# A change to a kernel

A Trainium2 kernel in Tile for eight cores. Each change is traced through the code before it is run; then its result is given, and at the end why.

## The inputs

From the reference program:

~~~python
kernel_name = 'mk_adj_ffn_d1_adj_r2_a5049e'
~~~

The reference program's inputs, by name, type and shape, before any split over the cores:

~~~text
x: bfloat16 [10000, 128]
adj: bfloat16 [10000, 10000]
L0_gnn_item_feat: bfloat16 [10000, 128]
L0_gnn_W_item: bfloat16 [128, 128]
L0_gnn_b_item: bfloat16 [128]
L0_gnn_W_user: bfloat16 [128, 128]
L0_gnn_b_user: bfloat16 [128]
L0_ffn_gate_w: bfloat16 [128, 8]
L0_ffn_gate_b: bfloat16 [8]
L0_ffn_W1: bfloat16 [8, 128, 256]
L0_ffn_b1: bfloat16 [8, 256]
L0_ffn_W2: bfloat16 [8, 256, 128]
L0_ffn_b2: bfloat16 [8, 128]
~~~

## The kernel

This version passes the check below.

~~~python
from concourse import bass, mybir
from concourse.kernels.custom_comms.operand import get_peer_info
from concourse.libnrt import ArmIdentity, PhysicalAddress
BF = mybir.dt.bfloat16
F32 = mybir.dt.float32
U32 = mybir.dt.uint32
ALU = mybir.AluOpType
ACT = mybir.ActivationFunctionType
ET = mybir.EngineType
NBLK = 10
ROWS = 1250
QC = 2500
NB = 40
FS = 320
FO = 32
NCH = 4
CB = NB // NCH
RANKS = list(range(8))
GROUPS = [(0, 4), (4, 7), (7, 9), (9, 10)]
PHYS = {ArmIdentity(k, n=128).logical: k for k in range(128)}
def route(logical):
    return get_peer_info(PhysicalAddress.from_phys(PHYS[logical]), PhysicalAddress.from_phys(PHYS[logical - logical % 8]))
def input_shard_spec():
    ax = ("core_a", "core_b", "hbm")
    return {"x": (ax, None), "adj": (ax, None)}
def kernel(tc, ins, outs):
    nc = tc.nc
    adj, x, feat = ins["adj"], ins["x"], ins["L0_gnn_item_feat"]
    out = outs[0]
    with (
        tc.sbuf_pool(name="const", bufs=1) as cp,
        tc.sbuf_pool(name="tr", bufs=2) as tp,
        tc.sbuf_pool(name="work", bufs=3) as wp,
        tc.sbuf_pool(name="work2", bufs=2) as wp2,
        tc.psum_pool(name="pagg", bufs=2) as pagg,
        tc.psum_pool(name="pmisc", bufs=1) as pm,
        tc.psum_pool(name="ph", bufs=2) as ph,
    ):
        nat = [cp.tile([128, 4, 4, 640], BF, name=f"nat{i}") for i in range(3)]
        F = cp.tile([128, NB, FS], BF, name="F")
        xs = cp.tile([128, NBLK, 128], BF, name="xs")
        w1 = cp.tile([128, 8, 256], BF, name="w1")
        w2 = cp.tile([128, 8, 2, 128], BF, name="w2")
        every = [cp.tile([128, 8, b - a, 128], BF, name=f"every{a}") for a, b in GROUPS]
        def ob(blk):
            i, (a, _) = next((i, g) for i, g in enumerate(GROUPS) if g[0] <= blk < g[1])
            return every[i][:, 0, blk - a, :]
        xnT = cp.tile([128, NBLK, 128], BF, name="xnT")
        mv1 = cp.tile([128, NBLK, 2], F32, name="mv1")
        rs1 = cp.tile([128, NBLK], F32, name="rs1")
        b1 = cp.tile([128, 2, 8], F32, name="b1")
        sa = [cp.tile([128, 131], BF, name=f"sa{i}") for i in range(2)]
        cwp = [cp.tile([128, 128], BF, name=f"cwp{i}") for i in range(2)]
        ys = [pm.tile([128, 4, 128], F32, name=f"y{i}") for i in range(2)]
        y = lambda e: ys[e % 2][:, e // 2 % 4, :]
        bank = lambda name: pm.tile([128, 512], F32, name=name)
        W = lambda name, shape, dt=F32: wp.tile(shape, dt, name=name)
        def load_adj(blk, ch):
            n = nat[blk % 3]
            c0 = ch * CB * 64
            w = min(CB * 64, QC - c0)
            for g in range(4):
                col = g * QC + c0
                if blk < 9:
                    nc.sync.dma_start(
                        out=n[g * 32:g * 32 + 32, ch, :, :w],
                        in_=adj[:1152, col:col + w].rearrange("(r j b) c -> b j r c", j=32, b=9)[blk])
                else:
                    base = adj[1152:, col:col + w]
                    nc.sync.dma_start(
                        out=n[g * 32:g * 32 + 26, ch, :, :w],
                        in_=bass.AP(base.tensor, base.offset, [[10000, 26], [24 * 10000, 4], [1, w]]))
            if blk == 3:
                nc.sync.dma_start(out=w2[:, 2 * ch:2 * ch + 2],
                                  in_=ins["L0_ffn_W2"][2 * ch:2 * ch + 2].rearrange("e (p k) d -> p e k d", k=2))
        def load_feat(ch):
            b0 = ch * CB
            b1_ = min(b0 + CB, NB - 1)
            for g in range(4):
                src = feat[g * QC:(g + 1) * QC, :]
                nc.sync.dma_start(
                    out=F[g * 32:g * 32 + 32, b0:b1_, FO:FO + 256],
                    in_=src[b0 * 64:b1_ * 64, :].rearrange("(b i q) c -> i b (q c)", i=32, q=2))
                if ch == NCH - 1:
                    nc.sync.dma_start(
                        out=F[g * 32:g * 32 + 2, NB - 1, FO:FO + 256],
                        in_=src[39 * 64:, :].rearrange("(i q) c -> i (q c)", q=2))
        def small(name, shape, src):
            t = cp.tile(shape, BF, name=name)
            nc.gpsimd.dma_start(out=t[:], in_=src)
            return t
        Ts, Ps = {}, {}
        def transpose_unit(blk, ch):
            if ch == 0:
                Ts[blk] = tp.tile([128, NB, 4, 32], U32, name="T")
            n = nat[blk % 3][:].bitcast(U32)
            nc.vector.transpose(
                out=Ts[blk][:, ch * CB:(ch + 1) * CB].rearrange("p b r j -> p r b j"),
                in_=n[:, ch, :, :].rearrange("p r (b i) -> p r b i", i=32))
        def stream_unit(blk, b0, n_):
            if b0 == 0:
                Ps[blk] = pagg.tile([128, 512], F32, name="P")
            Tb = Ts[blk][:].rearrange("p b r j -> p b (r j)").bitcast(BF).rearrange("p b (u q) -> p b u q", q=2)
            for b in range(b0, b0 + n_):
                for q in range(2):
                    nc.tensor.matmul(
                        Ps[blk][:, q:q + 129], lhsT=Tb[:, b, :, q], rhs=F[:, b, FO - 1 + q * 129:FO - 1 + q * 129 + 129],
                        start=(b == 0 and q == 0), stop=(b == NB - 1 and q == 1), skip_group_check=True)
        prologue = tc.manual_schedule(engines={ET.PE, ET.DVE, ET.Activation, ET.Pool, ET.SP})
        prologue.__enter__()
        nc.vector.memset(F[:, NB - 1, :], 0.0)
        nc.vector.memset(F[:, :, FO - 1:FO], 1.0)
        nc.vector.memset(F[:, :, FO + 256:FO + 257], 1.0)
        warm = cp.tile([1, 8], F32, name="warm")
        nc.vector.memset(warm[:], 0.0)
        nc.scalar.activation(out=warm[:], in_=warm[:], func=ACT.Gelu)
        wi_n = cp.tile([128, 128], BF, name="wi_n")
        wu_n = cp.tile([128, 128], BF, name="wu_n")
        for ch in range(NCH):
            load_adj(0, ch)
            load_feat(ch)
            if ch == 0:
                nc.sync.dma_start(out=xs[:, :9, :], in_=x[:1152, :].rearrange("(p b) c -> p b c", b=9))
            if ch == 1:
                nc.sync.dma_start(out=wi_n[:], in_=ins["L0_gnn_W_item"][:, :])
                nc.sync.dma_start(out=wu_n[:], in_=ins["L0_gnn_W_user"][:, :])
        ones = cp.tile([128, 128], F32, name="ones")
        nc.vector.memset(ones[:], 1.0)
        nc.vector.memset(xs[:, 9, :], 0.0)
        wi_p = cp.tile([128, 2, 128], BF, name="wi_p")
        nc.vector.memset(wi_p[:], 0.0)
        gb8 = cp.tile([128, 8], BF, name="gb8")
        nc.vector.memset(gb8[:], 0.0)
        b2 = cp.tile([128, 128], BF, name="b2")
        nc.vector.memset(b2[:], 0.0)
        b1n = cp.tile([128, 256], BF, name="b1n")
        nc.vector.memset(b1n[:], 0.0)
        mhalf = cp.tile([128, NBLK], F32, name="mhalf")
        nc.vector.memset(mhalf[:], -0.5)
        nc.gpsimd.memset(nat[0][:, 3, :, QC - 1920:], 0.0)
        ident = cp.tile([128, 128], F32, name="ident")
        nc.gpsimd.affine_select(out=ident[:], in_=ones[:], pattern=[[-1, 128]], base=0,
                                channel_multiplier=1, compare_op=ALU.is_equal, fill=0.0)
        identb = cp.tile([128, 128], BF, name="identb")
        nc.scalar.copy(out=identb[:], in_=ident[:])
        row = lambda e: identb[:, e:e + 1].broadcast_to([128, 128])
        for r in range(4):
            nc.gpsimd.dma_start(out=xs[r * 32:r * 32 + 26, 9, :], in_=x[1152 + r * 24:1152 + r * 24 + 26, :])
        nc.gpsimd.dma_start(out=b1n[0:8, :], in_=ins["L0_ffn_b1"][:, :])
        nc.gpsimd.dma_start(out=wi_p[:, 0, 0:1], in_=ins["L0_gnn_b_item"][:, None])
        nc.gpsimd.dma_start(out=wi_p[:, 1, 126:127], in_=ins["L0_gnn_b_item"][:, None])
        nc.gpsimd.dma_start(out=wi_p[:, 1, 127:128], in_=ins["L0_gnn_b_user"][:, None])
        nc.gpsimd.dma_start(out=gb8[0:1, :], in_=ins["L0_ffn_gate_b"][None, :])
        gw_b = small("gw_b", [128, 8], ins["L0_ffn_gate_w"][:, :])
        nc.gpsimd.dma_start(out=b2[0:8, :], in_=ins["L0_ffn_b2"][:, :])
        for t in sa:
            nc.gpsimd.memset(t[:, 130:131], 1.0)
        for t in cwp:
            nc.gpsimd.memset(t[:], 0.0)
        for i in (1, 2):
            nc.gpsimd.memset(nat[i][:, 3, :, QC - 1920:], 0.0)
        wiT = cp.tile([128, 2, 128], BF, name="wiT")
        wuT = cp.tile([128, 128], BF, name="wuT")
        gw = cp.tile([128, 8], BF, name="gw")
        iota = cp.tile([128, 8], F32, name="iota")
        for ch in range(NCH):
            load_adj(1, ch)
        for ch in range(NCH):
            load_adj(2, ch)
            nc.sync.dma_start(out=w1[:, 2 * ch:2 * ch + 2], in_=ins["L0_ffn_W1"][2 * ch:2 * ch + 2].rearrange("e d h -> d e h"))
        def ln_stats(b0, b1_):
            for blk in range(b0, b1_):
                st = wp.tile([128, 6], F32, name="st1")
                nc.vector.bn_stats(out=st[:], in_=xs[:, blk, :])
                nc.vector.bn_aggr(out=mv1[:, blk, :], in_=st[:])
        def ln_x():
            for blk in range(NBLK):
                nc.vector.tensor_scalar(out=ob(blk), in0=xs[:, blk, :], scalar1=mv1[:, blk, 0:1],
                                        scalar2=rs1[:, blk:blk + 1], op0=ALU.subtract, op1=ALU.mult)
        def ln_xT(b0, b1_):
            ptb = bank("C")[:].bitcast(BF)
            for blk in range(b0, b1_):
                nc.tensor.transpose(ptb[:, (blk - b0) * 128:(blk - b0 + 1) * 128], ob(blk), identb[:])
            nc.scalar.copy(out=xnT[:, b0:b1_, :], in_=ptb[:, :(b1_ - b0) * 128])
        def setup_weights():
            ptb = bank("A")[:].bitcast(BF)
            nc.scalar.copy(out=wi_p[:, 0, 1:128], in_=wi_n[:, 0:127])
            nc.scalar.copy(out=wi_p[:, 1, 125:126], in_=wi_n[:, 127:128])
            for k in range(2):
                nc.tensor.transpose(ptb[:, k * 128:k * 128 + 128], wi_p[:, k, :], identb[:])
            nc.tensor.transpose(ptb[:, 256:384], wu_n[:], identb[:])
            for k in range(2):
                nc.tensor.transpose(ptb[:, 384 + 128 * k:512 + 128 * k], b1nv[:, k, :], identb[:])
            nc.scalar.copy(out=wiT[:].rearrange("p k c -> p (k c)"), in_=ptb[:, 0:256])
            nc.scalar.copy(out=wuT[:], in_=ptb[:, 256:384])
            nc.scalar.copy(out=b1[:], in_=ptb[:, 384:640].rearrange("p (k e) -> p k e", k=2)[:, :, 0:8])
            nc.scalar.mul(out=gb8[:], in_=gb8[:], mul=0.5)
            nc.scalar.mul(out=gw[:], in_=gw_b[:], mul=0.5)
        def rstd_x():
            nc.gpsimd.tensor_scalar(out=rs1[:], in0=mv1[:, :, 1], scalar1=1e-5, scalar2=None, op0=ALU.add)
            nc.gpsimd.tensor_tensor(out=rs1[:], in0=rs1[:], in1=mhalf[:], op=ALU.pow)
            for e in range(8):
                nc.gpsimd.memset(iota[:, e:e + 1], float(e))
        def prologue_step(g):
            if g == 0:
                ln_x()
            if g == 2:
                setup_weights()
            if g in (5, 6, 7):
                ln_xT((g - 5) * 4, min((g - 4) * 4, NBLK))
        b1nv = b1n[:].rearrange("e (p k) -> e k p", k=2)
        transpose_unit(0, 0)
        ln_stats(0, 8)
        transpose_unit(0, 1)
        ln_stats(8, 10)
        rstd_x()
        load_adj(3, 0)
        load_adj(3, 1)
        prologue.__exit__(None, None, None)
        w1v = w1[:].rearrange("d e (p k) -> d e k p", k=2)
        class Post:
            def __init__(self, blk):
                self.blk = blk
            def sums_out(self):
                nc.scalar.copy(out=sa[self.blk % 2][:, 0:130], in_=Ps[self.blk][:, 0:130])
            def sums_T(self):
                ptb = bank("A")[:].bitcast(BF)
                nc.tensor.transpose(ptb[:, 0:128], sa[self.blk % 2][:, 0:128], identb[:])
                nc.tensor.transpose(ptb[:, 128:256], sa[self.blk % 2][:, 3:131], identb[:])
                self.aT = W("aT", [128, 2, 128], BF)
                nc.scalar.copy(out=self.aT[:].rearrange("p k c -> p (k c)"), in_=ptb[:, 0:256])
            def gnn(self):
                self.p2 = bank("A")
                p2 = self.p2[:, 0:128]
                nc.tensor.matmul(p2, lhsT=xnT[:, self.blk, :], rhs=wuT[:], start=True, stop=False)
                for k in range(2):
                    nc.tensor.matmul(p2, lhsT=self.aT[:, k, :], rhs=wiT[:, k, :], start=False, stop=(k == 1))
            def resid(self):
                self.x1 = W("x1", [128, 128])
                nc.vector.scalar_tensor_tensor(out=self.x1[:], in0=self.p2[:, 0:128], scalar=0.0, in1=xs[:, self.blk, :],
                                               op0=ALU.max, op1=ALU.add)
            def stats(self):
                self.st = W("st", [128, 6])
                nc.vector.bn_stats(out=self.st[:], in_=self.x1[:])
            def aggr(self):
                self.mv = W("mv", [128, 2])
                nc.vector.bn_aggr(out=self.mv[:], in_=self.st[:])
            def rstd(self):
                self.rs = W("rs", [128, 1])
                nc.gpsimd.tensor_scalar(out=self.rs[:], in0=self.mv[:, 1:2], scalar1=1e-5, scalar2=None, op0=ALU.add)
                nc.gpsimd.tensor_tensor(out=self.rs[:], in0=self.rs[:], in1=mhalf[:, 0:1], op=ALU.pow)
            def norm(self):
                nm = W("nm", [128, 1])
                nc.gpsimd.tensor_scalar(out=nm[:], in0=self.mv[:, 0:1], scalar1=self.rs[:], scalar2=-1.0, op0=ALU.mult, op1=ALU.mult)
                self.xn = W("xn", [128, 128])
                nc.scalar.activation(out=self.xn[:], in_=self.x1[:], func=ACT.Identity, bias=nm[:], scale=self.rs[:])
            def norm_dve(self):
                self.xn = W("xn", [128, 128])
                nc.vector.tensor_scalar(out=self.xn[:], in0=self.x1[:], scalar1=self.mv[:, 0:1], scalar2=self.rs[:],
                                        op0=ALU.subtract, op1=ALU.mult)
            def norm_T(self, fast=False, at="A"):
                p3 = bank(at)
                nc.tensor.transpose(p3[:, 0:128], self.xn[:], ident[:])
                self.nTb = W("nTb", [128, 128], BF)
                self.lo = W("lo", [128, 128], BF)
                if fast:
                    nc.vector.tensor_copy(out=self.nTb[:], in_=p3[:, 0:128])
                    nc.vector.tensor_sub(out=self.lo[:], in0=p3[:, 0:128], in1=self.nTb[:])
                else:
                    nT = W("nT", [128, 128])
                    nc.scalar.copy(out=nT[:], in_=p3[:, 0:128])
                    nc.gpsimd.tensor_copy(out=self.nTb[:], in_=nT[:])
                    nc.gpsimd.tensor_sub(out=self.lo[:], in0=nT[:], in1=self.nTb[:])
            def gate(self, at="C"):
                self.p4 = bank(at)
                nc.tensor.matmul(self.p4[:, 0:8], lhsT=row(0), rhs=gb8[:], start=True, stop=False)
                nc.tensor.matmul(self.p4[:, 0:8], lhsT=self.nTb[:], rhs=gw[:], start=False, stop=False)
                nc.tensor.matmul(self.p4[:, 0:8], lhsT=self.lo[:], rhs=gw[:], start=False, stop=True)
            def top(self):
                self.mx = W("mx", [128, 8])
                nc.vector.max(out=self.mx[:], in_=self.p4[:, 0:8])
            def top_i(self):
                self.ix = W("ix", [128, 8], U32)
                nc.vector.max_index(out=self.ix[:], in_max=self.mx[:], in_values=self.p4[:, 0:8])
            def tanh(self):
                self.th = W("th", [128, 8])
                nc.scalar.activation(out=self.th[:], in_=self.p4[:, 0:8], func=ACT.Tanh, scale=-1.0, bias=self.mx[:, 0:1])
            def mask(self, eng=None):
                eng = eng or nc.gpsimd
                ixf = W("ixf", [128, 2])
                eng.tensor_copy(out=ixf[:], in_=self.ix[:, 0:2])
                m0 = W("m0", [128, 8])
                eng.tensor_scalar(out=m0[:], in0=iota[:], scalar1=ixf[:, 0:1], scalar2=None, op0=ALU.is_equal)
                self.m = W("m1", [128, 8])
                eng.tensor_scalar(out=self.m[:], in0=iota[:], scalar1=ixf[:, 1:2], scalar2=None, op0=ALU.is_equal)
                eng.tensor_add(out=self.m[:], in0=self.m[:], in1=m0[:])
            def den(self):
                self.de = W("de", [128, 8])
                nc.vector.tensor_scalar(out=self.de[:], in0=self.th[:], scalar1=1.0, scalar2=None, op0=ALU.add)
            def den_r(self):
                nc.vector.reciprocal(out=self.de[:], in_=self.de[:])
            def exps(self):
                self.sm = W("sm", [128, 1])
                self.ex = W("ex", [128, 8])
                nc.vector.scalar_tensor_tensor(out=self.ex[:], in0=self.th[:], scalar=1.0, in1=self.de[:],
                                               op0=ALU.subtract, op1=ALU.mult, accum_out=self.sm[:])
            def sum_r(self):
                nc.vector.reciprocal(out=self.sm[:], in_=self.sm[:])
            def weights(self):
                self.cw = W("cw", [128, 8])
                nc.vector.scalar_tensor_tensor(out=self.cw[:], in0=self.ex[:], scalar=self.sm[:], in1=self.m[:],
                                               op0=ALU.mult, op1=ALU.mult)
            def weights_b(self, eng=None):
                (eng or nc.gpsimd).tensor_copy(out=cwp[self.blk % 2][:, 0:8], in_=self.cw[:])
            def weights_T(self, fast=False):
                ptb = bank("C")[:].bitcast(BF)
                nc.tensor.transpose(ptb[:, 0:128], cwp[self.blk % 2][:], identb[:])
                self.cT = W("cT", [128, 128], BF)
                if fast:
                    nc.vector.tensor_copy(out=self.cT[:], in_=ptb[:, 0:128])
                else:
                    nc.scalar.copy(out=self.cT[:], in_=ptb[:, 0:128])
            def bias2(self):
                self.p6 = bank("C")
                nc.tensor.matmul(self.p6[:, 0:128], lhsT=self.cT[:], rhs=b2[:], start=True, stop=True)
            def resid2(self):
                self.w = W("w", [128, 128])
                nc.vector.tensor_add(out=self.w[:], in0=self.p6[:, 0:128], in1=self.x1[:])
            def ffn1(self, e, at=None):
                if e == 0:
                    self.h1 = (tp if at else wp2).tile([128, 16, 128], BF, name=at or "h1")
                hp = ph.tile([128, 4, 128], F32, name="hp")
                for k in range(2):
                    nc.tensor.matmul(hp[:, k, :], lhsT=w1v[:, e, k, :], rhs=self.nTb[:], start=True, stop=True)
                for k in range(2):
                    nc.scalar.activation(out=self.h1[:, 2 * e + k, :], in_=hp[:, k, :], func=ACT.Gelu, bias=b1[:, k, e:e + 1])
            def ffn1_bias(self, c4):
                hp = ph.tile([128, 4, 128], F32, name="hp")
                for k in range(4):
                    nc.tensor.matmul(hp[:, k, :], lhsT=b1nv[:, k % 2, :], rhs=row(c4 * 2 + k // 2),
                                     start=(k == 0), stop=False, skip_group_check=True)
                return hp
            def ffn1_pair(self, c4, hp):
                if c4 == 0:
                    self.h1 = tp.tile([128, 16, 128], BF, name="T")
                for k in range(4):
                    nc.tensor.matmul(hp[:, k, :], lhsT=w1v[:, c4 * 2 + k // 2, k % 2, :], rhs=self.nTb[:],
                                     start=False, stop=True, skip_group_check=True)
                nc.scalar.activation(out=self.h1[:, c4 * 4:c4 * 4 + 4, :], in_=hp[:], func=ACT.Gelu)
            def ffn2(self, e, y=y, bias=False):
                if bias:
                    nc.tensor.matmul(y(e), lhsT=row(e), rhs=b2[:], start=True, stop=False)
                for k in range(2):
                    nc.tensor.matmul(y(e), lhsT=self.h1[:, 2 * e + k, :], rhs=w2[:, e, k, :],
                                     start=(k == 0 and not bias), stop=(k == 1))
            def scale(self, e):
                self.z = wp2.tile([128, 128], F32, name=f"z{e % 4}")
                nc.scalar.activation(out=self.z[:], in_=y(e), func=ACT.Identity, scale=self.cw[:, e:e + 1])
                self.zs = getattr(self, "zs", []) + [self.z]
            def add(self, e):
                nc.gpsimd.tensor_add(out=self.zs[e][:], in0=self.zs[e][:], in1=self.zs[e - 1][:])
            def finish(self, to=None):
                nc.gpsimd.tensor_add(out=ob(self.blk), in0=self.zs[7][:], in1=(to or self.w)[:])
            def acc(self, e, y=y):
                if e == 1:
                    self.v = W("v", [128, 128])
                    nc.vector.tensor_scalar(out=self.v[:], in0=y(e), scalar1=self.cw[:, e:e + 1], scalar2=None, op0=ALU.mult)
                else:
                    t = self.v if e % 2 else self.acc_to
                    first = self.acc_from if e == 0 else t
                    nc.vector.scalar_tensor_tensor(out=t[:], in0=y(e), scalar=self.cw[:, e:e + 1], in1=first[:],
                                                   op0=ALU.mult, op1=ALU.add)
                if e == 7:
                    nc.vector.tensor_add(out=ob(self.blk), in0=self.v[:], in1=self.acc_to[:])
            def op(self, o, part):
                if part == 0:
                    if 18 <= o < 26: self.scale(o - 18)
                    if 20 <= o < 27: self.add(o - 19)
                    if o == 27: self.finish()
                if part == 1:
                    if o == 0: self.sums_out()
                    if o == 1: self.sums_T()
                    if o == 2: self.gnn()
                    if o == 3: self.resid()
                    if o == 4: self.stats()
                    if o == 5:
                        self.aggr()
                        self.rstd()
                    if o == 7: self.norm()
                    if o == 8: self.norm_T()
                    if o == 9: self.gate()
                    if o == 10: self.top()
                    if o == 11:
                        self.top_i()
                        self.tanh()
                    if o == 12:
                        self.mask()
                        self.den()
                    if o == 13: self.den_r()
                    if o == 14: self.exps()
                    if o == 15: self.sum_r()
                    if o == 16:
                        self.weights()
                        self.weights_b()
                    if o == 20: self.weights_T()
                    if o == 21: self.bias2()
                    if o == 22: self.resid2()
                if part == 2:
                    if 10 <= o < 18: self.ffn1(o - 10)
                    if 17 <= o < 25: self.ffn2(o - 17)
        def send(i):
            for arm in tc.SwitchCoreId([ET.Pool], n=128):
                r = arm.logical % 8
                if r:
                    to = route(arm.logical)
                    cc.remote_dma(every[i][:, r], every[i][:, 0], remote_sem=cc.sems[i], pid=to.peer_pid,
                                  routing_id=to.peer_routing_id, dma_engine_mask=to.peer_dma_mask)
                else:
                    cc.wait_entry_barrier(synchronizes=[every[i][:, 0]])
        def store(i):
            b0, b1_ = GROUPS[i]
            ranks = out[:, :].rearrange("(r i) c -> r i c", r=8)
            for arm in tc.SwitchCoreId([ET.Pool, ET.SP], n=128):
                if arm.logical % 8 == 0:
                    n = sum(route(arm.logical + q).peer_dma_mask.bit_count() for q in RANKS[1:])
                    cc.wait_inc(cc.sems[i], n, acquire=[every[i][:, 1:]])
                    if b1_ <= 9:
                        nc.sync.dma_start(
                            out=ranks[:, :1152].rearrange("r (p b) c -> p r b c", b=9)[:, :, b0:b1_],
                            in_=every[i][:])
                    else:
                        for g in range(4):
                            n_ = 24 if g < 3 else 26
                            nc.sync.dma_start(
                                out=ranks[:, 1152 + 24 * g:1152 + 24 * g + n_].rearrange("r j c -> j r c"),
                                in_=every[i][g * 32:g * 32 + n_, :, 0, :])
        posts = [Post(b) for b in range(NBLK)]
        with (
            tc.collective(replica_groups=[RANKS], shared_outs=[t[:] for t in every], sems=len(GROUPS)) as cc,
            tc.manual_schedule(engines={ET.PE, ET.DVE, ET.Activation, ET.Pool, ET.SP}),
        ):
            ahead = 1
            for g in range(8 * NBLK):
                k, sl = divmod(g, 8)
                def post(part):
                    for b in range(max(k - 4, 0), k):
                        posts[b].op(g - 8 * (b + 1), part)
                post(0)
                post(2)
                stream_unit(k, sl * 5, 5)
                if g % 2 == 0:
                    while ahead < min(g // 2 + (1 if g >= 8 else 2), NCH * NBLK - 1):
                        ahead += 1
                        n, ch = divmod(ahead, NCH)
                        transpose_unit(n, ch)
                        if n + 3 < NBLK:
                            load_adj(n + 3, ch)
                if g < 8:
                    prologue_step(g)
                post(1)
                if g == 60:
                    send(0)
                if g == 72:
                    store(0)
            p6, p7, p8, p9 = posts[6:]
            def pair(p, c4):
                p.ffn1_pair(c4, p.ffn1_bias(c4))
            p9.sums_out()
            p9.sums_T()
            p8.norm_T(fast=True, at="C")
            p6.ffn2(7)
            p7.ffn1(6)
            p6.scale(6)
            p7.weights()
            p7.weights_b()
            p7.ffn1(7)
            p6.scale(7)
            p9.gnn()
            p9.resid()
            p9.stats()
            p9.aggr()
            p9.rstd()
            p6.add(5)
            p6.add(6)
            p6.add(7)
            p6.finish()
            send(1)
            p8.gate()
            p8.top()
            p8.top_i()
            p8.ffn1(0, "T")
            p8.tanh()
            p8.ffn1(1, "T")
            p8.mask(nc.vector)
            for e in range(4):
                p7.ffn2(e)
            p8.ffn1(2)
            p8.ffn1(3)
            p9.norm_dve()
            p8.den()
            p8.den_r()
            p9.norm_T(fast=True)
            p7.scale(0)
            p7.scale(1)
            p7.add(1)
            p8.exps()
            p8.sum_r()
            p8.weights()
            pair(p8, 2)
            pair(p9, 0)
            p9.gate(at="A")
            y8 = [pagg.tile([128, 4, 128], F32, name="P") for _ in range(2)]
            y8 = (lambda t: lambda e: t[e // 4][:, e % 4, :])(y8)
            for e in range(4):
                p8.ffn2(e, y8, bias=True)
            p8.acc_from, p8.acc_to = p8.x1, W("w", [128, 128])
            p8.acc(0, y8)
            p8.acc(1, y8)
            p9.top()
            p9.top_i()
            p9.tanh()
            p7.scale(2)
            p7.scale(3)
            p7.add(2)
            p7.add(3)
            pair(p8, 3)
            for e in range(4, 8):
                p7.ffn2(e)
            p7.weights_T()
            p8.acc(2, y8)
            p9.mask(nc.vector)
            p8.acc(3, y8)
            pair(p9, 1)
            p9.den()
            p7.scale(4)
            p7.scale(5)
            p7.add(4)
            p7.add(5)
            p9.den_r()
            for e in range(4, 8):
                p8.ffn2(e, y8, bias=True)
            pair(p9, 2)
            p7.bias2()
            p9.exps()
            p8.acc(4, y8)
            p9.sum_r()
            p8.acc(5, y8)
            p9.weights()
            p7.scale(6)
            p7.scale(7)
            p7.add(6)
            p7.add(7)
            p7.resid2()
            p7.finish()
            p8.acc(6, y8)
            p8.acc(7, y8)
            send(2)
            y9 = [bank("C")[:].rearrange("p (k c) -> p k c", c=128), bank("A")[:].rearrange("p (k c) -> p k c", c=128), *ys]
            y9 = (lambda t: lambda e: t[e // 2][:, e % 2, :])(y9)
            for e in range(4):
                p9.ffn2(e, y9, bias=True)
            pair(p9, 3)
            p9.acc_from, p9.acc_to = p9.x1, W("w", [128, 128])
            for e in range(4, 8):
                p9.ffn2(e, y9, bias=True)
            for e in range(8):
                p9.acc(e, y9)
            send(3)
            for i in (1, 2, 3):
                store(i)
~~~

## The check

Each version is built for the chip and then run in the instruction-level simulator with its race detector on. The run must end, and the outputs must be finite and agree with the reference within bounds. A version can fail by a data race, a semaphore race, a deadlock, NaN or inf, wrong values, a read of memory that it has not written, or a refusal by the build. The simulator fills memory that was never written with NaN and refuses most reads of bytes that still belong to an earlier tile. Tile gives a tile its slot at its first write; tiles of one tag take their slots in the order in which the code first writes them, while other ready work may be reordered; a deadlock over slots is found when the kernel is built.

## Change 1, to the kernel above

~~~diff
--- before.py
+++ after.py
@@ -388,23 +388,23 @@
                         self.rstd()
                     if o == 7: self.norm()
                     if o == 8: self.norm_T()
-                    if o == 9: self.gate()
-                    if o == 10: self.top()
-                    if o == 11:
+                    if o == 10: self.gate()
+                    if o == 11: self.top()
+                    if o == 12:
                         self.top_i()
                         self.tanh()
-                    if o == 12:
+                    if o == 13:
                         self.mask()
                         self.den()
-                    if o == 13: self.den_r()
-                    if o == 14: self.exps()
-                    if o == 15: self.sum_r()
-                    if o == 16:
+                    if o == 14: self.den_r()
+                    if o == 15: self.exps()
+                    if o == 16: self.sum_r()
+                    if o == 17:
                         self.weights()
                         self.weights_b()
-                    if o == 20: self.weights_T()
-                    if o == 21: self.bias2()
-                    if o == 22: self.resid2()
+                    if o == 21: self.weights_T()
+                    if o == 22: self.bias2()
+                    if o == 23: self.resid2()
                 if part == 2:
                     if 10 <= o < 18: self.ffn1(o - 10)
                     if 17 <= o < 25: self.ffn2(o - 17)
@@ -471,6 +471,7 @@
             p6.ffn2(7)
             p7.ffn1(6)
             p6.scale(6)
+            p7.sum_r()
             p7.weights()
             p7.weights_b()
             p7.ffn1(7)
~~~

### Trace

1. The diff, in order.
 - Hunk 1, `op` part 1. `gate` moves from o=9 to 10, `top` to 11, `top_i`/`tanh` to 12, `mask`/`den` to 13, `den_r` to 14, `exps` to 15, `sum_r` to 16, `weights`/`weights_b` to 17, `weights_T` to 21, `bias2` to 22, `resid2` to 23. This moves writes to PSUM tag "C" (bufs=1), `wp` tags mx, ix, th, ixf, m0, m1, de, sm, ex, cw, cT, w (bufs=3), and `cwp[blk % 2]`.
 - Hunk 2, tail. `p7.sum_r()` is added before `p7.weights()`. It touches tag sm on DVE.

2. Slots by hand. `posts[b].op(g - 8 * (b + 1), part)` with b from k-4 to k-1 gives each block o=0 to 31 while the loop lasts. For block 0, g=18 is the gate, g=25 is weights, g=31 is resid2 and g=35 is finish. The last trip, g=79 (k=9), has b=5 to 8. There p5 has o=31, p6 has o=23, p7 has o=15 and p8 has o=7. p9 never enters the loop.

3. Does the loop end cut off a moved operation? At g=79, p6 at o=23 runs `resid2` in part 1, the very last loop trip, so `self.w` exists for the tail's `p6.finish()`. p7 at o=15 runs `exps`. Its `sum_r` at o=16 would fall at g=80, which does not exist. The added `p7.sum_r()` supplies it once, and `p7.weights()` follows it. p8 stops at o=7 (`norm`), before any moved line, and the tail calls its `norm_T`, `gate`, `top`, `top_i`, `tanh`, `mask`, `den`, `den_r`, `exps`, `sum_r` and `weights` itself. No operation is missing or run twice.

4. Is `cw` written before its first use? Part 0 runs `if 18 <= o < 26: self.scale(o - 18)`, and within a trip `post(0)` comes before `post(1)`. `weights` is now at o=17 in part 1, so `scale(0)` at o=18 in part 0 is the next trip. For block 0 that is g=25 then g=26. The margin has shrunk from two trips to one, yet the code order is still write then read, and Tile generates the wait from DVE to ScalarE. Had the move been one slot larger, `self.cw` would not exist yet. At o=17 it holds.

5. Is every input of the moved chain older? `gate` at 10 reads `nTb` and `lo` from `norm_T` at 8. `top` at 11 reads `p4`; `tanh` at 12 reads `mx`. `mask` at 13 reads `ix` from 12, `den` at 13 reads `th`, `den_r` at 14 reads `de`, `exps` at 15 reads both. `sum_r` at 16 reads `sm`, and `weights` at 17 reads `ex`, `sm` and `m` from 13. `weights_b` fills `cwp[...][:, 0:8]` at 17, and `weights_T` reads it at 21. `bias2` at 22 reads `cT`; `resid2` at 23 reads `p6` and `x1`. `finish` at 27 reads `w`. All in order.

6. Bank "C" has one slot, so could a new tile be ordered before the last reader of the one before it? Taking o modulo 8, the events are gate 2, top 3, top_i/tanh 4, weights_T 5, bias2 6, resid2 7. In terms of block b, block b+1's gate is at o_b=18 with readers at 19 and 20. Block b's weights_T and its copy are at 21, bias2 at 22, resid2 at 23, and block b+2's gate at 26. Each tile's readers precede the next tile's first write, never in the same trip. The start-up users `ln_xT` at g=5, 6, 7 precede the first gate at g=18. Every slot wait therefore points backward in program order, with no cycle.

7. Bank "C" at the seam with the tail. p7's gate is at g=74 with readers at g=75 and 76. p6's weights_T is at 77, bias2 at 78 and resid2 at 79. The tail's first taker is `p8.norm_T(fast=True, at="C")`, after resid2. Then `p8.gate()` takes C after the two DVE reads of `p3`. The question of p8's transpose overtaking `resid2` closes, because resid2's read comes before it in the code and the release waits on all accessors.

8. Bank "A" is untouched: `norm_T` at o=8, `sums_T`, `gnn` and `resid` at 1 to 3. In trip slot 2, the older block's `gate` on C now precedes the newer block's `gnn` on A. Both sit on TensorE, whose matmuls the Trainium skill's TensorE page says start and complete in program order; the gate waits on Pool's `nTb` and `lo` from two trips earlier, which need nothing from that gnn. No circular wait.

9. Do three-slot tags survive the longer lives? `x1` lives from o=3 to 23, and block b+3 claims that slot at o_b=27. For p6 the claimant is p9's `resid`, in the tail after g=79. `w` goes p6, p8's `acc_to`, p7, p9, in first-write order; p9 takes p6's slot, which `p6.finish()` released earlier. `cw` lives from 17 to 25, short of the 24-trip reuse distance. `sm` for p7 is held from g=79 to the tail's weights, and the next claimants p8 and p9 take the other slots.

10. Is `cwp` overwritten too early? Buffer parity repeats every 16 trips. The write at 17 of block b+2 is o_b=33, after the read at 21. In the tail `p7.weights_b()` writes `cwp[1]`, last read by p5 at g=69, while p6 used `cwp[0]` at g=77. Columns 8 and up stay zero from the prologue memset, so no stale bytes appear.

11. The added `p7.sum_r()`: an in-place DVE reciprocal on an SBUF fp32 `[128, 1]`, legal there. Its predecessor on `sm` is the `accum_out` of `exps` on the same engine. The Trainium skill's VectorE page says a same-engine read-after-write is not made safe by DRAIN, so a semaphore matters; Tile tracks the write to `sm` and emits it, as for `weights` reading it next.

12. Does the send gate shift? Block 3's `finish` is at o=27, g=59, before `send(0)` at g=60; its `resid2` is now at g=55. `send(1)` still follows `p6.finish()`. These hold.

13. Weighing: arithmetic is unchanged and only issue times shift by one trip. The riskiest new access is `scale(0)` reading `cw`, closed by `if o == 17` running one trip before o=18; the next riskiest is p7's missing `sum_r`, closed by the added line. No fault was found, so a pass is the forecast.

Verdict before the run: it passes the check (chance of passing: 95 in 100).

### Result

The version passed the check.

## Why change 1 passed

A near version deadlocked:

~~~text
concourse.bass_interp.DeadlockException: Deadlock detected!
Tile C_907 (needed by I-908, InstMatmult from kernel.py::317) is waiting for a slot of tag 'C' (without tag= or offset=, a tile's tag is its name) of pool 'pmisc' (bufs=1); all of that tag's slots are held by C_851.
If the tiles on a line above must be live at the same time, raise bufs= for their tag or give some of them another tag.
Core 0, ins I-910, InstTensorCopy from kernel.py::322 deadlocked waiting for instruction I-908, InstMatmult from kernel.py::317 to complete in instruction I-910
[cut]
~~~

From that version to this one:

~~~diff
--- before.py
+++ after.py
@@ -403,7 +403,7 @@
                         self.weights()
                         self.weights_b()
-                    if o == 20: self.weights_T()
-                    if o == 21: self.bias2()
-                    if o == 22: self.resid2()
+                    if o == 21: self.weights_T()
+                    if o == 22: self.bias2()
+                    if o == 23: self.resid2()
                 if part == 2:
                     if 10 <= o < 18: self.ffn1(o - 10)
~~~

Bank "C" has one slot (`pmisc`, `bufs=1`). Block b+1's gate takes it at o_b=18 and reads it last in `top_i` and `tanh`, at o_b=20. `if o == 21: self.weights_T()` asks for it one trip later, so each claim follows the previous tile's last reader.

The near version kept `if o == 20: self.weights_T()`. Within one trip `for b in range(max(k - 4, 0), k)` serves the older block first. For blocks 0 and 1 at g=28, the `weights_T` transpose therefore comes before the `top_i` and `tanh` that must finish before the gate's tile is freed. Its `nc.scalar.copy` also stands before that `tanh` on ScalarE, and `tc.manual_schedule` lists `ET.Activation`; the deadlock fits that engine keeping the order of the code. The copy waits for the transpose, the transpose for the slot, the slot for `tanh`, and `tanh` for the copy.

The message names the slot wait: C_907 is held up by C_851. Counted back from the hunk headers, line 317 is the transpose in `weights_T` and line 322 its scalar copy. The claim of "C" just before a `weights_T` in the loop is the next block's gate, so with one slot C_851 is that gate's tile. The original kernel had `tanh` at o=11, hence o_b=19, ahead of 20. The rule, first writes of a tag in code order, comes from the stated check; the message shows the slot wait and its holder.

On a chip. No chip run of this version is shown, and a pass in the simulator leaves that open.

The trace in hindsight. The forecast was right. Step 6 decided it: its residues 2, 3, 4, 5, 6, 7 recount correctly, and readers at o_b=19 and 20 precede `weights_T` at 21. Steps 2, 3, 7, 9, 10 and 12 recount too: p6 at o=23 on g=79, p7 at o=15, the p5 read at g=69. Step 13 ranks `cw` as the riskiest access; that margin is real, one trip, but the near version broke at the "C" slot, which step 6 had closed. The pass settles the doubts about `resid2` at g=79 and the added `p7.sum_r()`.

To carry over. When stages of a software pipeline that share a one-slot PSUM tag are shifted, reduce their trip numbers modulo the block period and check that each claim comes after the last reader of the tile before it, including the order of blocks within one trip.
